# A change to a kernel

A Trainium2 kernel in raw Bass for eight cores. Each change is traced through the code before it is run; then its result is given, and at the end why.

## The inputs

The reference program's inputs, by name, type and shape, before any split over the cores:

~~~text
dense_ctx: float32 [512, 16]
ids: int32 [512, 64]
tbl_0: float32 [12500, 16]
tbl_1: float32 [1000, 16]
tbl_2: float32 [1000, 16]
tbl_3: float32 [125000, 16]
tbl_4: float32 [12500, 16]
tbl_5: float32 [1250, 16]
tbl_6: float32 [12500, 16]
tbl_7: float32 [125000, 16]
tbl_8: float32 [1000, 16]
tbl_9: float32 [1250, 16]
tbl_10: float32 [125000, 16]
tbl_11: float32 [12500, 16]
tbl_12: float32 [1250, 16]
tbl_13: float32 [125000, 16]
tbl_14: float32 [1250, 16]
tbl_15: float32 [1000, 16]
tbl_16: float32 [1250, 16]
tbl_17: float32 [1250, 16]
tbl_18: float32 [12500, 16]
tbl_19: float32 [1000, 16]
tbl_20: float32 [12500, 16]
tbl_21: float32 [12500, 16]
tbl_22: float32 [12500, 16]
tbl_23: float32 [125000, 16]
tbl_24: float32 [1250, 16]
tbl_25: float32 [12500, 16]
tbl_26: float32 [125000, 16]
tbl_27: float32 [1000, 16]
tbl_28: float32 [1250, 16]
tbl_29: float32 [1000, 16]
tbl_30: float32 [125000, 16]
tbl_31: float32 [1250, 16]
tbl_32: float32 [125000, 16]
tbl_33: float32 [12500, 16]
tbl_34: float32 [125000, 16]
tbl_35: float32 [1000, 16]
tbl_36: float32 [1250, 16]
tbl_37: float32 [1000, 16]
tbl_38: float32 [12500, 16]
tbl_39: float32 [12500, 16]
tbl_40: float32 [1250, 16]
tbl_41: float32 [125000, 16]
tbl_42: float32 [125000, 16]
tbl_43: float32 [12500, 16]
tbl_44: float32 [1250, 16]
tbl_45: float32 [1000, 16]
tbl_46: float32 [12500, 16]
tbl_47: float32 [125000, 16]
tbl_48: float32 [12500, 16]
tbl_49: float32 [1000, 16]
tbl_50: float32 [125000, 16]
tbl_51: float32 [12500, 16]
tbl_52: float32 [12500, 16]
tbl_53: float32 [1000, 16]
tbl_54: float32 [12500, 16]
tbl_55: float32 [1250, 16]
tbl_56: float32 [1000, 16]
tbl_57: float32 [1000, 16]
tbl_58: float32 [1000, 16]
tbl_59: float32 [1250, 16]
tbl_60: float32 [12500, 16]
tbl_61: float32 [1250, 16]
tbl_62: float32 [1250, 16]
tbl_63: float32 [1000, 16]
W_top1: float32 [400, 512]
b_top1: float32 [512]
W_top2: float32 [512, 256]
b_top2: float32 [256]
W_top3: float32 [256, 1]
L0_rec_W0: float32 [4096, 128]
L0_rec_W1: float32 [8192, 128]
L0_rec_W2: float32 [8192, 128]
~~~

## The kernel

This version passes the check below. Parts that the changes do not touch are left out, as marked.

~~~python
from contextlib import ExitStack
import numpy as np
import concourse.bass as bass
from concourse import mybir
ALU = mybir.AluOpType
ACT = mybir.ActivationFunctionType
AX = mybir.AxisListType
F32 = mybir.dt.float32
F32R = mybir.dt.float32r
I32 = mybir.dt.int32
CORES = 8
P = 128
B = 512
S = B // CORES
F = 64
D = 16
N = 128
TS = P // D
TILES = S // TS
H1, H2 = 512, 256
BLOCK = 32
GROUPS = [[0], [1], [2, 3], [4, 5], [6, 7]]
NG = len(GROUPS)
GROUP_OF = {t: g for g, tiles in enumerate(GROUPS) for t in tiles}
WIDE = max(len(tiles) for tiles in GROUPS) * P
WIDTH = [len(tiles) * P for tiles in GROUPS]
LOOKUPS = [len(tiles) * TS // 2 for tiles in GROUPS]
LOOKUP0 = [sum(LOOKUPS[:g]) for g in range(NG)]
TURN = 4
NT0 = BLOCK // 2 + 1
WARMUP = 9
TURN_LEAD = 2
TURNED = [1, 2, 3, 4, 8, 12, 16]
ZBUFS = 9
ZHBUFS = 4
SPLIT = [
    [],
    [],
    [16],
    [9, 10, 11, 12, 13, 14, 15, 16],
    [0, 2, 3, 6, 7, 8, 9, 10, 11, 12, 13, 14, 15, 16],
]
POOL_PRODUCTS = [[] for _ in GROUPS]
SPLITS = [(g, n) for g in range(NG) for n in SPLIT[g]]
SPLIT_INDEX = {gn: e for e, gn in enumerate(SPLITS)}
Z_INDEX = {}
for g in range(NG):
    for n in range(NT0):
        Z_INDEX[g, n] = sum((n in POOL_PRODUCTS[g]) == (m in POOL_PRODUCTS[h]) for h, m in Z_INDEX)
POOL_Z = [sum(len(POOL_PRODUCTS[h]) for h in range(g)) for g in range(NG + 1)]
DVE_Z = [g * NT0 - POOL_Z[g] for g in range(NG + 1)]
QUAD = 4
QUADS = F // QUAD
SLOTS = TILES * QUADS
YBANKS = 5
TMPS = 4
ROLES = [
    "DDFPPDPVPDPPDVPD",
    "FPDPPVPDPDPVPDPD",
    "FDPDPVPDPDPDPDPD",
    "FDPDPVPDPDPDPDPD",
    "FDPDPVPDPDPDPDPD",
    "FDPDPVPDPDPDPDPD",
    "FDPDPDPDPDPDPDDD",
    "FPPDPDPDPDVDVVDD",
]
ROLE = "".join(ROLES)
FIRST_D = [t * QUADS + ROLES[t].index("D") for t in range(TILES)]
ADD_LAG = 3
CHUNKS = 8
CH = F // CHUNKS
AHEAD = 3
WHOLE_QUADS = 11
EARLY = -1
HIGH_AT = [-1, 0, 1, 3, 4, 6, 8, 9]
LOW_AT = [1, 3, 13, 15, 17, 7, 9, 11]
HIGH_ORDER = sorted(range(CHUNKS), key=lambda c: HIGH_AT[c])
LOW_ORDER = sorted(range(CHUNKS), key=lambda c: LOW_AT[c])
# ... lines 79 to 81 left out
def spread(g, head, tail):
    first, last = GROUPS[g - 1][0] * QUADS + head, (GROUPS[g - 1][-1] + 1) * QUADS - tail
    return [first + j * (last - first) // (STEPS - 1) for j in range(STEPS)]
LO_LAG, L0_LAG = 2, 5
STEPS = NT0 + L0_LAG
HEAD = [None, 5, 1, 5, 0]
TAIL = [None, 5, 5, 5, 5]
STEP_SLOT = [None] + [spread(g, HEAD[g], TAIL[g]) for g in range(1, NG)]
POOL_LEAD = 2
POOL_PRODUCTS_AT = {}
for g in range(1, NG):
    for n in POOL_PRODUCTS[g]:
        POOL_PRODUCTS_AT.setdefault(STEP_SLOT[g][n] - POOL_LEAD, []).append((g, n))
W0_HI_SLOT, W0_LO_SLOT = 22, 25
HALVES = 5
HALVES_SLOT = [None] + [GROUPS[g][0] * QUADS - HALVES for g in range(1, NG)]
XT_AT = [None, 4, 1, 5, 0]
XT_SLOT = [None] + [GROUPS[g - 1][0] * QUADS + XT_AT[g] for g in range(1, NG)]
FOLD_SLOTS = [7, 8, 9, 10]
H1_SLOT = 11
G_SLOT = 13
BD_SLOT = 12
SH = S // 2
LIN1_BEFORE = 2
EARLY_FOLD = SLOTS - 2
L2_FROM = 126
L2_STEP = 5
COLS = P // SH
LOOKUP_FROM = {2: 0, 3: 12, 4: 30}
LOOKUP_SLOT = {}
for g in LOOKUP_FROM:
    for k in range(LOOKUPS[g]):
        LOOKUP_SLOT.setdefault(LOOKUP_FROM[g] + k, []).append((g, k))
EARLY_LOOKUPS = [(g, k) for g in range(NG) if g not in LOOKUP_FROM for k in range(LOOKUPS[g])]
def acc_ops():
    ops = [(k, 0, k) for k in range(SLOTS) if ROLE[k] == "D"]
    ops += [(v_slot(k), 1, k) for k in range(SLOTS) if ROLE[k] == "V"]
    return [k for _, _, k in sorted(ops)]
def v_slot(k):
    t = k // QUADS
    return min(k + (ADD_LAG if t < TILES - 1 else 1), (t + 1) * QUADS - 1)
ACC_INDEX = {k: e for e, k in enumerate(acc_ops())}
ACT_QUADS = [k for k in range(SLOTS) if ROLE[k] != "D"]
ACT_INDEX = {k: e for e, k in enumerate(ACT_QUADS)}
SECOND = [t * QUADS + ROLES[t].index("P") for t in range(TILES)]
POOL_QUADS = [k for k in range(SLOTS) if ROLE[k] == "P" and k not in SECOND]
CHAIN = {k: sum(m // QUADS == k // QUADS and m < k for m in POOL_QUADS) % 2 for k in POOL_QUADS}
CHAIN_INDEX = {k: sum(m < k and CHAIN[m] == CHAIN[k] for m in POOL_QUADS) for k in POOL_QUADS}
TMP_QUADS = [k for k in range(SLOTS) if ROLE[k] in "PV" and k not in SECOND]
TMP_INDEX = {k: e for e, k in enumerate(TMP_QUADS)}
CHUNKS_AT = {}
for c in range(CHUNKS):
    CHUNKS_AT.setdefault(min(k for k in range(WHOLE_QUADS, 2 * QUADS) if k % QUADS * QUAD // CH == c), []).append(c)
L2_FIELDS = {s: range(min(F, (s - L2_FROM) * L2_STEP), min(F, (s - L2_FROM + 1) * L2_STEP)) for s in range(L2_FROM, SLOTS)}
L2_LATE = range(min(F, max(0, SLOTS - L2_FROM) * L2_STEP), F)
W2_SLOT, W2_STEP = 34, 3
def accs_by(t):
    return sum(k < t * QUADS for k in ACC_INDEX)
def adds_by(t, chain):
    return sum(k < t * QUADS and CHAIN[k] == chain for k in POOL_QUADS)
def acts_by(t):
    return sum(k < t * QUADS for k in ACT_QUADS)
def tower(nc, tables, ids, mask, mask2, eye, eye2, eye4, w0a, w0b, w1, w2, dense, wt1, wt1d, bt1, wt2, bt2, wt3, y):
    with ExitStack() as ctx:
        def sb(name, shape, dt=F32):
            return ctx.enter_context(nc.sbuf_tensor(name, shape, dt))
        def psum(name, shape):
            return ctx.enter_context(nc.psum_tensor(name, shape, F32))
        def sem(name):
            return ctx.enter_context(nc.semaphore(name))
# ... lines 152 to 162 left out
        xa_turned = sb("xa_turned", [P, TURN - 1, WIDE])
        xb_turned = sb("xb_turned", [P, TURN, WIDE])
        w0 = sb("w0", [P, NT0, N])
        w0_hi = sb("w0_hi", [P, NT0, N], F32R)
        w0_lo = sb("w0_lo", [P, NT0, N], F32R)
        w1_hi = sb("w1_hi", [P, F * N], F32R)
        w1_lo = sb("w1_lo", [P, F * N], F32R)
        w2_sb = sb("w2_sb", [P, F, N])
        gbuf = sb("gbuf", [P, F, S])
        z = sb("z", [P, ZBUFS, WIDE])
        z_hi = sb("z_hi", [P, ZHBUFS, WIDE], F32R)
        z_lo = sb("z_lo", [P, ZHBUFS, WIDE], F32R)
        h0_hi = sb("h0_hi", [P, 2, WIDE], F32R)
        h0_lo = sb("h0_lo", [P, 2, WIDE], F32R)
        xs = sb("xs", [P, TILES, F])
        xs_hi = sb("xs_hi", [P, TILES, F], F32R)
        xs_lo = sb("xs_lo", [P, TILES, F], F32R)
        bd_hi = sb("bd_hi", [P, 2, TS // 2, F], F32R)
        bd_lo = sb("bd_lo", [P, 2, TS // 2, F], F32R)
        acc_d = sb("acc_d", [P, 2, QUAD * N])
        acc_p = sb("acc_p", [P, 2, 2, QUAD * N])
        tmp = sb("tmp", [P, TMPS, QUAD * N])
        h1 = sb("h1", [P, 2, N])
        h1_hi = sb("h1_hi", [P, 2, N], F32R)
# ... lines 187 to 206 left out
        masks_in = sem("masks_in")
        w0_in = [sem("w0_in0"), sem("w0_in1"), sem("w0_in2")]
        w0_sum = [sem("w0_sum0"), sem("w0_sum1"), sem("w0_sum2")]
        w0_hi_ready = sem("w0_hi_ready")
        w0_lo_ready = sem("w0_lo_ready")
        w1_in = [sem(f"w1_in{c}") for c in range(CHUNKS)]
        w1_hi_ready = sem("w1_hi_ready")
        w1_lo_ready = sem("w1_lo_ready")
        w2_in = sem("w2_in")
# ... lines 216 to 219 left out
        base_in = [None, None] + [sem(f"base_in{g}") for g in range(2, NG)]
        turned = sem("turned")
        z_ready = sem("z_ready")
        z_pool = sem("z_pool")
        z_used = sem("z_used")
        z_hi_ready = sem("z_hi_ready")
        z_lo_ready = sem("z_lo_ready")
        h0_whole_ready = sem("h0_whole_ready")
        h0_hi_ready = sem("h0_hi_ready")
        h0_lo_ready = sem("h0_lo_ready")
# ... lines 230 to 236 left out
        y_ready = sem("y_ready")
        act_quad = sem("act_quad")
        acc_half = sem("acc_half")
        pool_add = [sem("pool_add0"), sem("pool_add1")]
        fold = sem("fold")
        bd_ready = sem("bd_ready")
        g_ready = sem("g_ready")
# ... lines 244 to 267 left out
        W0_PARTS = [(1, 6), (6, 11), (11, NT0 - 1)]
# ... lines 269 to 275 left out
        TOP_LOADED = 16 * len(top_loads)
        block = ctx.enter_context(nc.Block())
        def raw_cols(g, rows):
            k = LOOKUP0[g]
            return raw[rows, k:k + LOOKUPS[g], :].rearrange("p k d -> p (k d)")
        def base_pieces(g):
            half, buf = WIDTH[g] // 2, g % 2
            pieces = []
            for h in range(2):
                cols, r0 = slice(h * half, (h + 1) * half), h * F
                pieces += [(xa[0:F, buf, cols], raw_cols(g, slice(r0, r0 + F))),
                           (xb[0:F, buf, cols], raw_cols(g, slice(r0, r0 + F))),
                           (xa[F:P, buf, cols], raw_cols(g, slice(r0, r0 + F))),
                           (xb[F:F + BLOCK, buf, cols], raw_cols(g, slice(r0 + BLOCK, r0 + F))),
                           (xb[F + BLOCK:P, buf, cols], raw_cols(g, slice(r0, r0 + BLOCK)))]
            return pieces
        def wait_product(engine, g, n):
            if n in POOL_PRODUCTS[g]:
                engine.wait_ge(z_pool, Z_INDEX[g, n] + 1)
            else:
                engine.wait_ge(z_ready, Z_INDEX[g, n] + 1)
        def make_product(engine, nc_engine, g, n, done):
            a, b = (0, TURN) if n == NT0 - 1 else (n // TURN, n % TURN)
            cols, zi = slice(0, WIDTH[g]), g * NT0 + n
            if n > 0 or g > 0:
                engine.wait_ge(turned, g * len(TURNED) + sum(m <= n for m in TURNED))
            if zi >= ZBUFS:
                engine.wait_ge(z_used, zi - ZBUFS + 1)
            in_a = xa_turned[:, a - 1, cols] if a else xa[:, g % 2, cols]
            in_b = xb_turned[:, b - 1, cols] if b else xb[:, g % 2, cols]
            nc_engine.tensor_tensor(z[:, zi % ZBUFS, cols], in_a, in_b, ALU.mult).then_inc(done, 1)
        def wait_base(engine, g):
            if g == 0:
                engine.wait_ge(base_act, 5)
                engine.wait_ge(base_dve, 5)
            elif g == 1:
                engine.wait_ge(base1_act, 10)
            else:
                engine.wait_ge(base_in[g], 16 * 10)
        def every_other_pair(ap, odd):
            return ap.rearrange("p (a b m) n -> p a b (m n)", b=2, m=2)[:, :, odd, :]
        def quads(sl):
            return sl.rearrange("p (m n) -> p m n", n=N)
        @block.sync
        def _(sp):
            sp.dma_start(ids_sb[:], ids).then_inc(ids_in, 16)
            for part, (a, b) in enumerate(W0_PARTS):
# ... lines 323 to 327 left out
                if part == 0:
                    sp.dma_start(ident[:], eye).then_inc(ident_in, 16)
            for c in range(CHUNKS):
                if c >= AHEAD:
                    sp.wait_ge(w1_in[c - AHEAD], 16)
                sp.dma_start(stage[c], w1[:, c * CH:(c + 1) * CH, :]).then_inc(w1_in[c], 16)
                if c == 0:
                    sp.dma_start(mask_sb[:], mask).then_inc(masks_in, 16)
                    sp.dma_start(half_mask[:], mask2).then_inc(masks_in, 16)
            def bring_base(g):
                sp.wait_ge(looked_up[g], 16 * LOOKUPS[g])
                sp.wait_ge(z_ready, DVE_Z[g - 1])
                if POOL_Z[g - 1] > 0:
                    sp.wait_ge(z_pool, POOL_Z[g - 1])
                sp.wait_ge(xt_ready, g - 1)
                for out, in_ in base_pieces(g):
                    sp.dma_start(out, in_).then_inc(base_in[g], 16)
            bring_base(2)
            sp.wait_ge(y_ready, WHOLE_QUADS)
            sp.wait_ge(w1_hi_ready, CHUNKS)
            sp.wait_ge(w1_lo_ready, len(LOW_ORDER))
            bring_base(3)
            for e, c in enumerate(range(0, F, CH)):
                sp.wait_ge(y_ready, W2_SLOT + e * W2_STEP)
                for odd in range(2):
                    sp.dma_start(every_other_pair(w2_sb[:, c:c + CH, :], odd), every_other_pair(w2[:, c:c + CH, :], odd)).then_inc(w2_in, 16)
            bring_base(4)
            sp.wait_ge(z_used, NG * NT0)
            for out, in_ in top_loads:
                sp.dma_start(out, in_).then_inc(top_in, 16)
            sp.wait_ge(y_in_sbuf, 1)
            sp.dma_start(y, y_sb[:]).then_inc(y_out, 16)
            sp.wait_ge(y_out, 16)
        @block.gpsimd
        def _(pool):
            def lookup(g, k):
                col = LOOKUP0[g] + k
                nc.gpsimd.indirect_dma_start(out=raw[:, col, :], out_offset=None, in_=tables,
                                             in_offset=bass.IndirectOffsetOnAxis(ap=idx[:, col:col + 1], axis=0)
                                             ).then_inc(looked_up[g], 16)
            def block_diagonal(t):
                g = GROUP_OF[t]
                pool.wait_ge(xs_ready, g + 1)
                pool.wait_ge(xs_hi_ready, g + 1)
                if t == GROUPS[g][0]:
                    tiles = slice(t, t + len(GROUPS[g]))
                    nc.gpsimd.tensor_tensor(xs_lo[:, tiles, :], xs[:, tiles, :], xs_hi[:, tiles, :].bitcast(F32),
                                            ALU.subtract).then_inc(xs_lo_ready, 1)
                if t >= 2:
                    pool.wait_ge(g_ready, t - 1)
                pool.wait_ge(xs_lo_ready, g + 1)
                for out, in_ in ((bd_hi, xs_hi), (bd_lo, xs_lo)):
                    nc.gpsimd.tensor_tensor(out[:, t % 2], in_[:, t:t + 1, :].bitcast(F32).to_broadcast([P, TS // 2, F]),
                                            half_mask[:].unsqueeze(2).to_broadcast([P, TS // 2, F]), ALU.mult).then_inc(bd_ready, 1)
            def add(k):
                t = k // QUADS
                chain = CHAIN[k]
                pool.wait_ge(act_quad, ACT_INDEX[k] + 1)
                if CHAIN_INDEX[k] > 0:
                    pool.wait_ge(pool_add[chain], 16 * CHAIN_INDEX[k])
                nc.gpsimd.dma_start(acc_p[:, t % 2, chain, :], tmp[:, TMP_INDEX[k] % TMPS, :], accum_op=ALU.add
                                    ).then_inc(pool_add[chain], 16)
            pool.wait_ge(ids_in, 16)
            nc.gpsimd.tensor_tensor(idx[:], ids_sb[:, 0:S // 2], ids_sb[:, S // 2:].to_broadcast([P, S // 2]), ALU.add).then_inc(idx_ready, 1)
            pool.wait_ge(idx_ready, 1)
            for n, (g, k) in enumerate(EARLY_LOOKUPS):
                if n == LOOKUPS[0]:
                    nc.gpsimd.memset(y_sb[:], 0.0).then_inc(lookups_issued, 1)
                lookup(g, k)
            pool.wait_ge(masks_in, 16 * 2)
            for s in range(SLOTS):
                if s % QUADS == BD_SLOT:
                    block_diagonal(s // QUADS)
                for g, n in POOL_PRODUCTS_AT.get(s, ()):
                    if n == POOL_PRODUCTS[g][0]:
                        wait_base(pool, g)
                    make_product(pool, nc.gpsimd, g, n, z_pool)
                for g, k in LOOKUP_SLOT.get(s, ()):
                    lookup(g, k)
                if s in CHAIN:
                    add(s)
            for g in range(NG):
                pool.wait_ge(looked_up[g], 16 * LOOKUPS[g])
        @block.scalar
        def _(act):
            def copy(out, in_, done):
                nc.scalar.activation(out, in_, ACT.Copy).then_inc(done, 1)
            def w1_high(c):
                act.wait_ge(w1_in[c], 16)
                copy(w1_hi[:, c * CH * N:(c + 1) * CH * N], stage[c].rearrange("p i n -> p (i n)"), w1_hi_ready)
            def high(g):
                act.wait_ge(z_used, (g + 1) * NT0)
                if g >= 2:
                    act.wait_ge(y_ready, (GROUPS[g - 2][-1] + 1) * QUADS)
                copy(h0_hi[:, g % 2, 0:WIDTH[g]], l0acc[:, 0:WIDTH[g]], h0_hi_ready)
            def x_out(g):
                act.wait_ge(xt_ready, g + 1)
                n = len(GROUPS[g])
                tiles, x = slice(GROUPS[g][0], GROUPS[g][0] + n), xt[:, 0:n * F].rearrange("p (t i) -> p t i", i=F)
                copy(xs[:, tiles, :], x, xs_ready)
                act.wait_ge(xs_ready, g + 1)
                copy(xs_hi[:, tiles, :], xs[:, tiles, :], xs_hi_ready)
            def z_high(g, n):
                i = SPLIT_INDEX[g, n]
                wait_product(act, g, n)
                if i >= ZHBUFS:
                    act.wait_ge(z_used, SPLITS[i - ZHBUFS][0] * NT0 + SPLITS[i - ZHBUFS][1] + 1)
                copy(z_hi[:, i % ZHBUFS, 0:WIDTH[g]], z[:, (g * NT0 + n) % ZBUFS, 0:WIDTH[g]], z_hi_ready)
            def scale(k):
                t, q = k // QUADS, k % QUADS
                if ROLE[k] == "F" or k == SECOND[t]:
                    act.wait_ge(xs_ready, GROUP_OF[t] + 1)
                    if t >= 2:
                        act.wait_ge(fold, 4 * (t - 2) + 2)
                    out = acc_p[:, t % 2, 0 if ROLE[k] == "F" else 1, :]
                else:
                    m = TMP_INDEX[k]
                    if m >= TMPS:
                        before = TMP_QUADS[m - TMPS]
                        if ROLE[before] == "P":
                            act.wait_ge(pool_add[CHAIN[before]], 16 * (CHAIN_INDEX[before] + 1))
                        else:
                            act.wait_ge(acc_half, 2 * ACC_INDEX[before] + 2)
                    out = tmp[:, m % TMPS, :]
                act.wait_ge(y_ready, k + 1)
                for m in range(QUAD):
                    i = q * QUAD + m
                    ins = nc.scalar.activation(out[:, m * N:(m + 1) * N], yq[:, k % YBANKS, m * N:(m + 1) * N], ACT.Copy,
                                               scale=xs[:, t, i:i + 1])
                ins.then_inc(act_quad, 1)
            def g_out(t):
                act.wait_ge(g_ready, t + 1)
                for half in range(2 if t < TILES - 1 else 1):
                    s0 = t * TS + half * TS // 2
                    copy(gbuf[:, :, s0:s0 + TS // 2].rearrange("p i s -> p s i"), g_halves[half].rearrange("p (s i) -> p s i", i=F),
                         g_taken)
            def h1_high(t):
                act.wait_ge(fold, 4 * t + 4)
                if t >= 2:
                    act.wait_ge(g_ready, t - 1)
                copy(h1_hi[:, t % 2, :], h1[:, t % 2, :], h1_hi_ready)
            act.wait_ge(looked_up[0], 16 * LOOKUPS[0])
            for out, in_ in base_pieces(0)[1::2]:
                copy(out, in_, base_act)
            x_out(0)
            for e, c in enumerate(HIGH_ORDER):
                if e == HIGH0_AFTER:
                    act.wait_ge(z_used, NT0)
                    copy(h0_whole[:], l0acc[:, 0:P], h0_whole_ready)
                    high(0)
                if HIGH_AT[c] == EARLY:
                    w1_high(c)
            for s in range(SLOTS):
# ... lines 481 to 484 left out
                if s == BASE1_AT:
                    act.wait_ge(looked_up[1], 16 * LOOKUPS[1])
                    for out, in_ in base_pieces(1):
                        copy(out, in_, base1_act)
                if s == W0_HI_SLOT:
                    for part in range(len(W0_PARTS)):
                        act.wait_ge(w0_sum[part], 1)
                    copy(w0_hi[:], w0[:], w0_hi_ready)
                if ROLE[s] != "D":
                    scale(s)
                if t >= 1 and q == H1_SLOT:
                    h1_high(t - 1)
                if t >= 1 and q == G_SLOT + 1:
                    g_out(t - 1)
                for g in range(1, NG):
                    if s == XT_SLOT[g]:
                        x_out(g)
                    for j in range(STEPS):
                        if s == STEP_SLOT[g][j] and j in SPLIT[g]:
                            z_high(g, j)
                    if s == HALVES_SLOT[g]:
                        high(g)
            h1_high(TILES - 1)
            act.wait_ge(l2_ready, 1)
            copy(h2part[:, 0, :], l2_out[0], h2part_ready)
            g_out(TILES - 1)
            act.wait_ge(g_taken_last, 1)
            copy(h1sum[:], small[:, 0:S], h2sum_ready)
            act.wait_ge(l2_ready, 2)
            copy(h2part[:, 1, :], l2_out[1], h2part_ready)
            act.wait_ge(top_in, TOP_LOADED)
            for m in range(0, H1 // P, 2):
                act.wait_ge(lin1, m + 1)
                nc.scalar.activation(hid1[:, m, :], yq[:, m, 0:S], ACT.Relu, bias=bt1_sb[:, m:m + 1]).then_inc(hid1_act, 1)
        @block.vector
        def _(dve):
            def w0_add(part):
                a, b = W0_PARTS[part]
                dve.wait_ge(w0_in[part], 32)
                nc.vector.tensor_tensor(w0[:, a:b, :], w0[:, a:b, :], w0b_sb[:, a - 1:b - 1, :], ALU.add).then_inc(w0_sum[part], 1)
            def w1_low(c):
                cols = slice(c * CH * N, (c + 1) * CH * N)
                dve.wait_ge(w1_hi_ready, HIGH_ORDER.index(c) + 1)
                nc.vector.tensor_tensor(w1_lo[:, cols], stage[c].rearrange("p i n -> p (i n)"), w1_hi[:, cols].bitcast(F32),
                                        ALU.subtract).then_inc(w1_lo_ready, 1)
            def turn(g, n):
                cols = slice(0, WIDTH[g])
                if n < TURN:
                    out, in_, by = xb_turned[:, n - 1, cols], xb[:, g % 2, cols], n
                elif n == NT0 - 1:
                    out, in_, by = xb_turned[:, TURN - 1, cols], xb[:, g % 2, cols], n
                else:
                    out, in_, by = xa_turned[:, n // TURN - 1, cols], xa[:, g % 2, cols], -n
                nc.vector.stream_shuffle(out, in_, [(u + by) % BLOCK for u in range(BLOCK)]).then_inc(turned, 1)
            def product(g, n):
                if n == 0:
                    wait_base(dve, g)
                    if g >= 1 and POOL_Z[g] > 0:
                        dve.wait_ge(z_pool, POOL_Z[g])
                    for first in range(1, TURN_LEAD):
                        turn(g, first)
                if n not in POOL_PRODUCTS[g]:
                    make_product(dve, nc.vector, g, n, z_ready)
                if n + TURN_LEAD in TURNED:
                    turn(g, n + TURN_LEAD)
            def z_low(g, n):
                i, cols = SPLIT_INDEX[g, n], slice(0, WIDTH[g])
                dve.wait_ge(z_hi_ready, i + 1)
                nc.vector.tensor_tensor(z_lo[:, i % ZHBUFS, cols], z[:, (g * NT0 + n) % ZBUFS, cols],
                                        z_hi[:, i % ZHBUFS, cols].bitcast(F32), ALU.subtract).then_inc(z_lo_ready, 1)
            def low(g):
                cols = slice(0, WIDTH[g])
                dve.wait_ge(h0_hi_ready, g + 1)
                nc.vector.tensor_tensor(h0_lo[:, g % 2, cols], l0acc[:, cols], h0_hi[:, g % 2, cols].bitcast(F32),
                                        ALU.subtract).then_inc(h0_lo_ready, 1)
                first = GROUPS[g][0] * TS
                nc.vector.tensor_reduce(h0sum[:, first:first + WIDTH[g] // D], l0acc[:, cols].rearrange("p (s d) -> p s d", d=D),
                                        AX.X, ALU.add).then_inc(h0_summed, 1)
            def h1_low(t):
                dve.wait_ge(h1_hi_ready, t + 1)
                nc.vector.tensor_tensor(h1_lo[:, t % 2, :], h1[:, t % 2, :], h1_hi[:, t % 2, :].bitcast(F32),
                                        ALU.subtract).then_inc(h1_lo_ready, 1)
            def accumulate(k):
                t, q = k // QUADS, k % QUADS
                e, acc = ACC_INDEX[k], acc_d[:, t % 2, :]
                dve.wait_ge(y_ready, k + 1)
                if k == SLOTS - 1:
                    dve.wait_ge(fold, 4 * t + 1)
                if k == FIRST_D[t]:
                    dve.wait_ge(xs_ready, GROUP_OF[t] + 1)
                    if t >= 2:
                        dve.wait_ge(fold, 4 * (t - 1))
                    nc.vector.tensor_tensor(quads(acc), quads(yq[:, k % YBANKS, :]),
                                            xs[:, t, q * QUAD:(q + 1) * QUAD].unsqueeze(2).to_broadcast([P, QUAD, N]),
                                            ALU.mult).then_inc(acc_half, 2)
                    return
                for m in range(QUAD):
                    i, cols = q * QUAD + m, slice(m * N, (m + 1) * N)
                    if m % 2 == 0:
                        dve.wait_ge(acc_half, 2 * e - 1 + m // 2)
                    ins = nc.vector.scalar_tensor_tensor(out=acc[:, cols], in0=yq[:, k % YBANKS, cols], scalar=xs[:, t, i:i + 1],
                                                         in1=acc[:, cols], op0=ALU.mult, op1=ALU.add)
                    if m % 2 == 1:
                        ins.then_inc(acc_half, 1)
            def add(k):
                e, acc = ACC_INDEX[k], acc_d[:, (k // QUADS) % 2, :]
                dve.wait_ge(act_quad, ACT_INDEX[k] + 1)
                dve.wait_ge(acc_half, 2 * e)
                nc.vector.tensor_tensor(acc, acc, tmp[:, TMP_INDEX[k] % TMPS, :], ALU.add).then_inc(acc_half, 2)
            def fold_step(t, step):
                acc = acc_d[:, t % 2, :]
                if step < 2:
                    last = t == TILES - 1
                    if step == 0:
                        dve.wait_ge(acc_half, 2 * (accs_by(t + 1) - last))
                        dve.wait_ge(act_quad, acts_by(t + 1))
                    else:
                        dve.wait_ge(fold, 4 * t + 1)
                        if last:
                            dve.wait_ge(acc_half, 2 * accs_by(t + 1))
                    dve.wait_ge(pool_add[step], 16 * adds_by(t + 1, step))
                    nc.vector.tensor_tensor(acc, acc, acc_p[:, t % 2, step, :], ALU.add).then_inc(fold, 1)
                elif step == 2:
                    dve.wait_ge(fold, 4 * t + 2)
                    nc.vector.tensor_tensor(acc[:, 0:2 * N], acc[:, 0:2 * N], acc[:, 2 * N:4 * N], ALU.add).then_inc(fold, 1)
                else:
                    dve.wait_ge(fold, 4 * t + 3)
                    if t >= 2:
                        dve.wait_ge(g_ready, t - 1)
                    nc.vector.tensor_tensor(h1[:, t % 2, :], acc[:, 0:N], acc[:, N:2 * N], ALU.add).then_inc(fold, 1)
            nc.vector.memset(acc_d[:, 0, :], 0.0).then_inc(warmup_ready, 1)
            nc.vector.memset(ones[:], 1.0).then_inc(ones_ready, 1)
            w0_add(0)
            w0_add(1)
            dve.wait_ge(looked_up[0], 16 * LOOKUPS[0])
            for out, in_ in base_pieces(0)[0::2]:
                nc.vector.tensor_copy(out, in_).then_inc(base_dve, 1)
            for n in range(NT0):
                if n == W0_SUM_AT:
# ... lines 624 to 629 left out
            for s in range(SLOTS):
                t, q = s // QUADS, s % QUADS
                for c in LOW_ORDER:
                    if LOW_AT[c] == s:
                        w1_low(c)
                if s == W0_LO_SLOT:
                    dve.wait_ge(w0_hi_ready, 1)
                    nc.vector.tensor_tensor(w0_lo[:], w0[:], w0_hi[:].bitcast(F32), ALU.subtract).then_inc(w0_lo_ready, 1)
                if ROLE[s] == "D":
                    accumulate(s)
                for k in range(t * QUADS, s + 1):
                    if ROLE[k] == "V" and v_slot(k) == s:
                        add(k)
                if t >= 1 and q in FOLD_SLOTS:
                    fold_step(t - 1, FOLD_SLOTS.index(q))
                if s == EARLY_FOLD:
                    fold_step(TILES - 1, 0)
                if t >= 1 and q == H1_SLOT + 1:
                    h1_low(t - 1)
                for g in range(1, NG):
                    for j in range(STEPS):
                        if s == STEP_SLOT[g][j] and j < NT0:
                            product(g, j)
                        if s == STEP_SLOT[g][j] and j - LO_LAG in SPLIT[g]:
                            z_low(g, j - LO_LAG)
                    if s == HALVES_SLOT[g]:
                        low(g)
            for step in range(1, 4):
                fold_step(TILES - 1, step)
            h1_low(TILES - 1)
            dve.wait_ge(g_ready, TILES)
            s0 = S - TS // 2
            nc.vector.tensor_copy(gbuf[:, :, s0:S].rearrange("p i s -> p s i"), g_halves[1].rearrange("p (s i) -> p s i", i=F)
                                  ).then_inc(g_taken_last, 1)
            dve.wait_ge(h2turned, 1)
            nc.vector.tensor_copy(h2sum[:], h2_out).then_inc(h2sum_ready, 1)
            dve.wait_ge(top_in, TOP_LOADED)
            for m in range(1, H1 // P, 2):
# ... lines 668 to 675 left out
        def _(pe):
            def turn_x(g):
                if g == 1:
                    pe.wait_ge(base1_act, 10)
                elif g > 1:
                    pe.wait_ge(base_in[g], 16 * 10)
                if g > 0:
                    pe.wait_ge(h0_lo_ready, g)
                    pe.wait_ge(h0_summed, g)
                for j in range(len(GROUPS[g])):
                    ins = nc.tensor.transpose(xt[:, j * F:(j + 1) * F], xa[0:F, g % 2, j * P:(j + 1) * P], ident[0:F, 0:F])
                ins.then_inc(xt_ready, 1)
            def contract(g, n):
                zi, out = g * NT0 + n, l0acc[:, 0:WIDTH[g]]
                if n == 0:
                    pe.wait_ge(xs_ready, g + 1)
                first, last = n == 0, n == NT0 - 1
                if n in SPLIT[g]:
                    i = SPLIT_INDEX[g, n]
                    pe.wait_ge(z_lo_ready, i + 1)
                    if i == 0:
                        pe.wait_ge(w0_lo_ready, 1)
                    hi, lo = z_hi[:, i % ZHBUFS, 0:WIDTH[g]], z_lo[:, i % ZHBUFS, 0:WIDTH[g]]
                    nc.tensor.matmul(out, w0_hi[:, n, :], hi, start=first, stop=False)
                    nc.tensor.matmul(out, w0_lo[:, n, :], hi, start=False, stop=False)
                    nc.tensor.matmul(out, w0_hi[:, n, :], lo, start=False, stop=last).then_inc(z_used, 1)
                else:
                    wait_product(pe, g, n)
                    nc.tensor.matmul(out, w0[:, n, :], z[:, zi % ZBUFS, 0:WIDTH[g]], start=first, stop=last).then_inc(z_used, 1)
            def bank_free(k):
                if ROLE[k] == "D":
                    pe.wait_ge(acc_half, 2 * ACC_INDEX[k] + 2)
                else:
                    pe.wait_ge(act_quad, ACT_INDEX[k] + 1)
            def l2_free():
                pe.wait_ge(h0_summed, NG)
                pe.wait_ge(xs_ready, NG)
                pe.wait_ge(w2_in, 32 * CHUNKS)
                pe.wait_ge(g_taken, TILES)
            def quad(k):
# ... lines 716 to 737 left out
            def layer2(half, i):
                rows = slice(i % COLS * SH, (i % COLS + 1) * SH)
                ins = nc.tensor.matmul(l2_out[half][rows, :], gbuf[:, i, half * SH:(half + 1) * SH], w2_sb[:, i, :],
                                       start=(i < COLS), stop=(i >= F - COLS))
                if i == F - 1:
                    ins.then_inc(l2_ready, 1)
            def h2_turn(half):
                pe.wait_ge(h2part_ready, half + 1)
                ins = nc.tensor.matmul(h2_out[:, half * SH:(half + 1) * SH], h2part[:, half, :], ident4[:], start=True, stop=True)
                if half == 1:
                    ins.then_inc(h2turned, 1)
            def lin1_h1(m):
                nc.tensor.matmul(yq[:, m, 0:S], wt1_sb[:, 1, m * P:(m + 1) * P], h1sum[:], start=False, stop=False)
# ... lines 751 to 799 left out
            def lin1_first(m):
                bank_free(SLOTS - 1 - (SLOTS - 1 - m) % YBANKS)
                cols = slice(m * P, (m + 1) * P)
                nc.tensor.matmul(yq[:, m, 0:S], wt1_sb[:, 0, cols], h0sum[:], start=True, stop=False)
                nc.tensor.matmul(yq[:, m, 0:S], wt1d_sb[:, cols], dense_t[:], start=False, stop=False)
# ... lines 805 to 837 left out
def kernel(**inputs):
# ... lines 839 to 844 left out
    part, tile = np.arange(P)[:, None], np.arange(NT0)[None, :]
# ... lines 846 to 848 left out
    first = BLOCK * np.array([0, 1, 0, 1])[quadrant] + (row - by_a) % BLOCK
    second = BLOCK * np.array([0, 1, 1, 0])[quadrant] + (row + by_b) % BLOCK
    w0 = a["L0_rec_W0"]
    def by_rows(w, rows):
        return np.ascontiguousarray(w.reshape(-1, rows, w.shape[-1]).transpose(1, 0, 2))
# ... lines 854 to 877 left out
    args = [nc.dram_tensor(n, x.shape, mybir.dt.from_np(x.dtype), kind="ExternalInput").ap() for n, x in maps[0].items()]
    args.append(nc.dram_tensor("y_dram", (1, S), F32, kind="ExternalOutput").ap())
# ... lines 880 to 883 left out
~~~

## The check

Each version is built for the chip and then run in the instruction-level simulator with its race detector on. The run must end, and the outputs must be finite and agree with the reference within bounds. A version can fail by a data race, a semaphore race, a deadlock, NaN or inf, wrong values, a read of memory that it has not written, or a refusal by the build. The simulator fills memory that was never written with NaN and refuses most reads of bytes that still belong to an earlier tile. The race detector takes semaphore waits and drains, with what follows from them, as order. Queue order serves between TensorE's matmuls and transposes, except in the row-tile case below; on another engine it does not order a compute instruction's write after an earlier compute instruction's read, whatever the distance. It also counts as data races, when nothing orders them, two engines on one PSUM bank and 32-partition quadrant, reads included; two matmuls from different row tiles of one tiling mode into one bank and quadrant; and two Pool instructions in which different Q7 cores both read or both write the same 16 partitions, the cores being counted from each operand's start partition. A wait on an engine's compute instruction covers its earlier compute instructions. Most reads of SBUF or PSUM bytes last written under another tensor's name are refused, padding included.

## Change 1, to the kernel above

~~~diff
--- before.py
+++ after.py
@@ -31,39 +31,23 @@
 WARMUP = 9
 TURN_LEAD = 2
 TURNED = [1, 2, 3, 4, 8, 12, 16]
-ZBUFS = 9
-ZHBUFS = 4
-SPLIT = [
-    [],
-    [],
-    [16],
-    [9, 10, 11, 12, 13, 14, 15, 16],
-    [0, 2, 3, 6, 7, 8, 9, 10, 11, 12, 13, 14, 15, 16],
-]
-POOL_PRODUCTS = [[] for _ in GROUPS]
-SPLITS = [(g, n) for g in range(NG) for n in SPLIT[g]]
-SPLIT_INDEX = {gn: e for e, gn in enumerate(SPLITS)}
-Z_INDEX = {}
-for g in range(NG):
-    for n in range(NT0):
-        Z_INDEX[g, n] = sum((n in POOL_PRODUCTS[g]) == (m in POOL_PRODUCTS[h]) for h, m in Z_INDEX)
-POOL_Z = [sum(len(POOL_PRODUCTS[h]) for h in range(g)) for g in range(NG + 1)]
-DVE_Z = [g * NT0 - POOL_Z[g] for g in range(NG + 1)]
+ZBUFS = 13
 QUAD = 4
 QUADS = F // QUAD
 SLOTS = TILES * QUADS
 YBANKS = 5
-TMPS = 4
+TMPS = 6
 ROLES = [
-    "DDFPPDPVPDPPDVPD",
-    "FPDPPVPDPDPVPDPD",
-    "FDPDPVPDPDPDPDPD",
-    "FDPDPVPDPDPDPDPD",
-    "FDPDPVPDPDPDPDPD",
-    "FDPDPVPDPDPDPDPD",
-    "FDPDPDPDPDPDPDDD",
-    "FPPDPDPDPDVDVVDD",
+    "DDPPPDPPDPPDVPDP",
+    "PDPPDPPDPVPDPPDP",
+    "PDPDPPDPPDVPDPPD",
+    "PDPDPPDPPDVPDPPD",
+    "PDPDPPDPPDVPDPPD",
+    "PDPDPPDPPDVPDPPD",
+    "PDPDPDPDPDPDPDPD",
+    "PPPDPPDPVDVVDDVD",
 ]
+ACCS = 3
 ROLE = "".join(ROLES)
 FIRST_D = [t * QUADS + ROLES[t].index("D") for t in range(TILES)]
 ADD_LAG = 3
@@ -82,36 +66,32 @@
 def spread(g, head, tail):
     first, last = GROUPS[g - 1][0] * QUADS + head, (GROUPS[g - 1][-1] + 1) * QUADS - tail
     return [first + j * (last - first) // (STEPS - 1) for j in range(STEPS)]
-LO_LAG, L0_LAG = 2, 5
+L0_LAG = 3
 STEPS = NT0 + L0_LAG
 HEAD = [None, 5, 1, 5, 0]
 TAIL = [None, 5, 5, 5, 5]
 STEP_SLOT = [None] + [spread(g, HEAD[g], TAIL[g]) for g in range(1, NG)]
-POOL_LEAD = 2
-POOL_PRODUCTS_AT = {}
-for g in range(1, NG):
-    for n in POOL_PRODUCTS[g]:
-        POOL_PRODUCTS_AT.setdefault(STEP_SLOT[g][n] - POOL_LEAD, []).append((g, n))
-W0_HI_SLOT, W0_LO_SLOT = 22, 25
 HALVES = 5
 HALVES_SLOT = [None] + [GROUPS[g][0] * QUADS - HALVES for g in range(1, NG)]
 XT_AT = [None, 4, 1, 5, 0]
 XT_SLOT = [None] + [GROUPS[g - 1][0] * QUADS + XT_AT[g] for g in range(1, NG)]
-FOLD_SLOTS = [7, 8, 9, 10]
-H1_SLOT = 11
-G_SLOT = 13
+FOLD_SLOTS = [5, 6, 7, 8, 9]
+FOLDS = len(FOLD_SLOTS)
+H1_SLOT = 10
+G_SLOT = 15
 BD_SLOT = 12
 SH = S // 2
 LIN1_BEFORE = 2
-EARLY_FOLD = SLOTS - 2
+EARLY_FOLD_SLOT, EARLY_FOLDS = SLOTS - 2, 2
 L2_FROM = 126
 L2_STEP = 5
 COLS = P // SH
-LOOKUP_FROM = {2: 0, 3: 12, 4: 30}
+LOOKUP_FROM = {3: 6, 4: 32}
+LOOKUP_STEP = 2
 LOOKUP_SLOT = {}
 for g in LOOKUP_FROM:
     for k in range(LOOKUPS[g]):
-        LOOKUP_SLOT.setdefault(LOOKUP_FROM[g] + k, []).append((g, k))
+        LOOKUP_SLOT.setdefault(LOOKUP_FROM[g] + LOOKUP_STEP * k, []).append((g, k))
 EARLY_LOOKUPS = [(g, k) for g in range(NG) if g not in LOOKUP_FROM for k in range(LOOKUPS[g])]
 def acc_ops():
     ops = [(k, 0, k) for k in range(SLOTS) if ROLE[k] == "D"]
@@ -123,18 +103,19 @@
 ACC_INDEX = {k: e for e, k in enumerate(acc_ops())}
 ACT_QUADS = [k for k in range(SLOTS) if ROLE[k] != "D"]
 ACT_INDEX = {k: e for e, k in enumerate(ACT_QUADS)}
-SECOND = [t * QUADS + ROLES[t].index("P") for t in range(TILES)]
-POOL_QUADS = [k for k in range(SLOTS) if ROLE[k] == "P" and k not in SECOND]
-CHAIN = {k: sum(m // QUADS == k // QUADS and m < k for m in POOL_QUADS) % 2 for k in POOL_QUADS}
+FIRST_P = [[t * QUADS + q for q in range(QUADS) if ROLES[t][q] == "P"][0:ACCS] for t in range(TILES)]
+DIRECT = {k: j for first in FIRST_P for j, k in enumerate(first)}
+POOL_QUADS = [k for k in range(SLOTS) if ROLE[k] == "P" and k not in DIRECT]
+CHAIN = {k: sum(m // QUADS == k // QUADS and m < k for m in POOL_QUADS) % ACCS for k in POOL_QUADS}
 CHAIN_INDEX = {k: sum(m < k and CHAIN[m] == CHAIN[k] for m in POOL_QUADS) for k in POOL_QUADS}
-TMP_QUADS = [k for k in range(SLOTS) if ROLE[k] in "PV" and k not in SECOND]
+TMP_QUADS = [k for k in range(SLOTS) if ROLE[k] in "PV" and k not in DIRECT]
 TMP_INDEX = {k: e for e, k in enumerate(TMP_QUADS)}
 CHUNKS_AT = {}
 for c in range(CHUNKS):
     CHUNKS_AT.setdefault(min(k for k in range(WHOLE_QUADS, 2 * QUADS) if k % QUADS * QUAD // CH == c), []).append(c)
 L2_FIELDS = {s: range(min(F, (s - L2_FROM) * L2_STEP), min(F, (s - L2_FROM + 1) * L2_STEP)) for s in range(L2_FROM, SLOTS)}
 L2_LATE = range(min(F, max(0, SLOTS - L2_FROM) * L2_STEP), F)
-W2_SLOT, W2_STEP = 34, 3
+W2_SLOT, W2_STEP, W2_LATE = 34, 5, 5
 def accs_by(t):
     return sum(k < t * QUADS for k in ACC_INDEX)
 def adds_by(t, chain):
@@ -163,15 +144,11 @@
         xa_turned = sb("xa_turned", [P, TURN - 1, WIDE])
         xb_turned = sb("xb_turned", [P, TURN, WIDE])
         w0 = sb("w0", [P, NT0, N])
-        w0_hi = sb("w0_hi", [P, NT0, N], F32R)
-        w0_lo = sb("w0_lo", [P, NT0, N], F32R)
         w1_hi = sb("w1_hi", [P, F * N], F32R)
         w1_lo = sb("w1_lo", [P, F * N], F32R)
         w2_sb = sb("w2_sb", [P, F, N])
         gbuf = sb("gbuf", [P, F, S])
         z = sb("z", [P, ZBUFS, WIDE])
-        z_hi = sb("z_hi", [P, ZHBUFS, WIDE], F32R)
-        z_lo = sb("z_lo", [P, ZHBUFS, WIDE], F32R)
         h0_hi = sb("h0_hi", [P, 2, WIDE], F32R)
         h0_lo = sb("h0_lo", [P, 2, WIDE], F32R)
         xs = sb("xs", [P, TILES, F])
@@ -180,7 +157,7 @@
         bd_hi = sb("bd_hi", [P, 2, TS // 2, F], F32R)
         bd_lo = sb("bd_lo", [P, 2, TS // 2, F], F32R)
         acc_d = sb("acc_d", [P, 2, QUAD * N])
-        acc_p = sb("acc_p", [P, 2, 2, QUAD * N])
+        acc_p = sb("acc_p", [P, 2, ACCS, QUAD * N])
         tmp = sb("tmp", [P, TMPS, QUAD * N])
         h1 = sb("h1", [P, 2, N])
         h1_hi = sb("h1_hi", [P, 2, N], F32R)
@@ -207,8 +184,6 @@
         masks_in = sem("masks_in")
         w0_in = [sem("w0_in0"), sem("w0_in1"), sem("w0_in2")]
         w0_sum = [sem("w0_sum0"), sem("w0_sum1"), sem("w0_sum2")]
-        w0_hi_ready = sem("w0_hi_ready")
-        w0_lo_ready = sem("w0_lo_ready")
         w1_in = [sem(f"w1_in{c}") for c in range(CHUNKS)]
         w1_hi_ready = sem("w1_hi_ready")
         w1_lo_ready = sem("w1_lo_ready")
@@ -220,10 +195,7 @@
         base_in = [None, None] + [sem(f"base_in{g}") for g in range(2, NG)]
         turned = sem("turned")
         z_ready = sem("z_ready")
-        z_pool = sem("z_pool")
         z_used = sem("z_used")
-        z_hi_ready = sem("z_hi_ready")
-        z_lo_ready = sem("z_lo_ready")
         h0_whole_ready = sem("h0_whole_ready")
         h0_hi_ready = sem("h0_hi_ready")
         h0_lo_ready = sem("h0_lo_ready")
@@ -237,7 +209,7 @@
         y_ready = sem("y_ready")
         act_quad = sem("act_quad")
         acc_half = sem("acc_half")
-        pool_add = [sem("pool_add0"), sem("pool_add1")]
+        pool_add = [sem(f"pool_add{j}") for j in range(ACCS)]
         fold = sem("fold")
         bd_ready = sem("bd_ready")
         g_ready = sem("g_ready")
@@ -290,10 +262,7 @@
                            (xb[F + BLOCK:P, buf, cols], raw_cols(g, slice(r0, r0 + BLOCK)))]
             return pieces
         def wait_product(engine, g, n):
-            if n in POOL_PRODUCTS[g]:
-                engine.wait_ge(z_pool, Z_INDEX[g, n] + 1)
-            else:
-                engine.wait_ge(z_ready, Z_INDEX[g, n] + 1)
+            engine.wait_ge(z_ready, g * NT0 + n + 1)
         def make_product(engine, nc_engine, g, n, done):
             a, b = (0, TURN) if n == NT0 - 1 else (n // TURN, n % TURN)
             cols, zi = slice(0, WIDTH[g]), g * NT0 + n
@@ -336,9 +305,7 @@
                     sp.dma_start(half_mask[:], mask2).then_inc(masks_in, 16)
             def bring_base(g):
                 sp.wait_ge(looked_up[g], 16 * LOOKUPS[g])
-                sp.wait_ge(z_ready, DVE_Z[g - 1])
-                if POOL_Z[g - 1] > 0:
-                    sp.wait_ge(z_pool, POOL_Z[g - 1])
+                sp.wait_ge(z_ready, (g - 1) * NT0)
                 sp.wait_ge(xt_ready, g - 1)
                 for out, in_ in base_pieces(g):
                     sp.dma_start(out, in_).then_inc(base_in[g], 16)
@@ -347,11 +314,12 @@
             sp.wait_ge(w1_hi_ready, CHUNKS)
             sp.wait_ge(w1_lo_ready, len(LOW_ORDER))
             bring_base(3)
-            for e, c in enumerate(range(0, F, CH)):
+            for e in range(2 * CHUNKS):
+                if e == W2_LATE:
+                    bring_base(4)
+                c = e // 2 * CH
                 sp.wait_ge(y_ready, W2_SLOT + e * W2_STEP)
-                for odd in range(2):
-                    sp.dma_start(every_other_pair(w2_sb[:, c:c + CH, :], odd), every_other_pair(w2[:, c:c + CH, :], odd)).then_inc(w2_in, 16)
-            bring_base(4)
+                sp.dma_start(every_other_pair(w2_sb[:, c:c + CH, :], e % 2), every_other_pair(w2[:, c:c + CH, :], e % 2)).then_inc(w2_in, 16)
             sp.wait_ge(z_used, NG * NT0)
             for out, in_ in top_loads:
                 sp.dma_start(out, in_).then_inc(top_in, 16)
@@ -398,10 +366,6 @@
             for s in range(SLOTS):
                 if s % QUADS == BD_SLOT:
                     block_diagonal(s // QUADS)
-                for g, n in POOL_PRODUCTS_AT.get(s, ()):
-                    if n == POOL_PRODUCTS[g][0]:
-                        wait_base(pool, g)
-                    make_product(pool, nc.gpsimd, g, n, z_pool)
                 for g, k in LOOKUP_SLOT.get(s, ()):
                     lookup(g, k)
                 if s in CHAIN:
@@ -427,19 +391,13 @@
                 copy(xs[:, tiles, :], x, xs_ready)
                 act.wait_ge(xs_ready, g + 1)
                 copy(xs_hi[:, tiles, :], xs[:, tiles, :], xs_hi_ready)
-            def z_high(g, n):
-                i = SPLIT_INDEX[g, n]
-                wait_product(act, g, n)
-                if i >= ZHBUFS:
-                    act.wait_ge(z_used, SPLITS[i - ZHBUFS][0] * NT0 + SPLITS[i - ZHBUFS][1] + 1)
-                copy(z_hi[:, i % ZHBUFS, 0:WIDTH[g]], z[:, (g * NT0 + n) % ZBUFS, 0:WIDTH[g]], z_hi_ready)
             def scale(k):
                 t, q = k // QUADS, k % QUADS
-                if ROLE[k] == "F" or k == SECOND[t]:
+                if k in DIRECT:
                     act.wait_ge(xs_ready, GROUP_OF[t] + 1)
                     if t >= 2:
-                        act.wait_ge(fold, 4 * (t - 2) + 2)
-                    out = acc_p[:, t % 2, 0 if ROLE[k] == "F" else 1, :]
+                        act.wait_ge(fold, FOLDS * (t - 2) + ACCS)
+                    out = acc_p[:, t % 2, DIRECT[k], :]
                 else:
                     m = TMP_INDEX[k]
                     if m >= TMPS:
@@ -462,7 +420,7 @@
                     copy(gbuf[:, :, s0:s0 + TS // 2].rearrange("p i s -> p s i"), g_halves[half].rearrange("p (s i) -> p s i", i=F),
                          g_taken)
             def h1_high(t):
-                act.wait_ge(fold, 4 * t + 4)
+                act.wait_ge(fold, FOLDS * t + FOLDS)
                 if t >= 2:
                     act.wait_ge(g_ready, t - 1)
                 copy(h1_hi[:, t % 2, :], h1[:, t % 2, :], h1_hi_ready)
@@ -486,24 +444,19 @@
                     act.wait_ge(looked_up[1], 16 * LOOKUPS[1])
                     for out, in_ in base_pieces(1):
                         copy(out, in_, base1_act)
-                if s == W0_HI_SLOT:
-                    for part in range(len(W0_PARTS)):
-                        act.wait_ge(w0_sum[part], 1)
-                    copy(w0_hi[:], w0[:], w0_hi_ready)
+                for g in range(1, NG):
+                    if s == XT_SLOT[g] + 1:
+                        x_out(g)
                 if ROLE[s] != "D":
                     scale(s)
                 if t >= 1 and q == H1_SLOT:
                     h1_high(t - 1)
-                if t >= 1 and q == G_SLOT + 1:
-                    g_out(t - 1)
+                if t >= 2 and q == 0:
+                    g_out(t - 2)
                 for g in range(1, NG):
-                    if s == XT_SLOT[g]:
-                        x_out(g)
-                    for j in range(STEPS):
-                        if s == STEP_SLOT[g][j] and j in SPLIT[g]:
-                            z_high(g, j)
                     if s == HALVES_SLOT[g]:
                         high(g)
+            g_out(TILES - 2)
             h1_high(TILES - 1)
             act.wait_ge(l2_ready, 1)
             copy(h2part[:, 0, :], l2_out[0], h2part_ready)
@@ -539,19 +492,11 @@
             def product(g, n):
                 if n == 0:
                     wait_base(dve, g)
-                    if g >= 1 and POOL_Z[g] > 0:
-                        dve.wait_ge(z_pool, POOL_Z[g])
                     for first in range(1, TURN_LEAD):
                         turn(g, first)
-                if n not in POOL_PRODUCTS[g]:
-                    make_product(dve, nc.vector, g, n, z_ready)
+                make_product(dve, nc.vector, g, n, z_ready)
                 if n + TURN_LEAD in TURNED:
                     turn(g, n + TURN_LEAD)
-            def z_low(g, n):
-                i, cols = SPLIT_INDEX[g, n], slice(0, WIDTH[g])
-                dve.wait_ge(z_hi_ready, i + 1)
-                nc.vector.tensor_tensor(z_lo[:, i % ZHBUFS, cols], z[:, (g * NT0 + n) % ZBUFS, cols],
-                                        z_hi[:, i % ZHBUFS, cols].bitcast(F32), ALU.subtract).then_inc(z_lo_ready, 1)
             def low(g):
                 cols = slice(0, WIDTH[g])
                 dve.wait_ge(h0_hi_ready, g + 1)
@@ -569,11 +514,11 @@
                 e, acc = ACC_INDEX[k], acc_d[:, t % 2, :]
                 dve.wait_ge(y_ready, k + 1)
                 if k == SLOTS - 1:
-                    dve.wait_ge(fold, 4 * t + 1)
+                    dve.wait_ge(fold, FOLDS * t + EARLY_FOLDS)
                 if k == FIRST_D[t]:
                     dve.wait_ge(xs_ready, GROUP_OF[t] + 1)
                     if t >= 2:
-                        dve.wait_ge(fold, 4 * (t - 1))
+                        dve.wait_ge(fold, FOLDS * (t - 1))
                     nc.vector.tensor_tensor(quads(acc), quads(yq[:, k % YBANKS, :]),
                                             xs[:, t, q * QUAD:(q + 1) * QUAD].unsqueeze(2).to_broadcast([P, QUAD, N]),
                                             ALU.mult).then_inc(acc_half, 2)
@@ -593,22 +538,19 @@
                 nc.vector.tensor_tensor(acc, acc, tmp[:, TMP_INDEX[k] % TMPS, :], ALU.add).then_inc(acc_half, 2)
             def fold_step(t, step):
                 acc = acc_d[:, t % 2, :]
-                if step < 2:
-                    last = t == TILES - 1
-                    if step == 0:
-                        dve.wait_ge(acc_half, 2 * (accs_by(t + 1) - last))
-                        dve.wait_ge(act_quad, acts_by(t + 1))
-                    else:
-                        dve.wait_ge(fold, 4 * t + 1)
-                        if last:
-                            dve.wait_ge(acc_half, 2 * accs_by(t + 1))
+                if step < ACCS:
+                    late = t == TILES - 1 and step < EARLY_FOLDS
+                    dve.wait_ge(acc_half, 2 * (accs_by(t + 1) - late))
+                    dve.wait_ge(act_quad, acts_by(t + 1))
+                    if step > 0:
+                        dve.wait_ge(fold, FOLDS * t + step)
                     dve.wait_ge(pool_add[step], 16 * adds_by(t + 1, step))
                     nc.vector.tensor_tensor(acc, acc, acc_p[:, t % 2, step, :], ALU.add).then_inc(fold, 1)
-                elif step == 2:
-                    dve.wait_ge(fold, 4 * t + 2)
+                elif step == ACCS:
+                    dve.wait_ge(fold, FOLDS * t + step)
                     nc.vector.tensor_tensor(acc[:, 0:2 * N], acc[:, 0:2 * N], acc[:, 2 * N:4 * N], ALU.add).then_inc(fold, 1)
                 else:
-                    dve.wait_ge(fold, 4 * t + 3)
+                    dve.wait_ge(fold, FOLDS * t + step)
                     if t >= 2:
                         dve.wait_ge(g_ready, t - 1)
                     nc.vector.tensor_tensor(h1[:, t % 2, :], acc[:, 0:N], acc[:, N:2 * N], ALU.add).then_inc(fold, 1)
@@ -632,9 +574,6 @@
                 for c in LOW_ORDER:
                     if LOW_AT[c] == s:
                         w1_low(c)
-                if s == W0_LO_SLOT:
-                    dve.wait_ge(w0_hi_ready, 1)
-                    nc.vector.tensor_tensor(w0_lo[:], w0[:], w0_hi[:].bitcast(F32), ALU.subtract).then_inc(w0_lo_ready, 1)
                 if ROLE[s] == "D":
                     accumulate(s)
                 for k in range(t * QUADS, s + 1):
@@ -642,19 +581,18 @@
                         add(k)
                 if t >= 1 and q in FOLD_SLOTS:
                     fold_step(t - 1, FOLD_SLOTS.index(q))
-                if s == EARLY_FOLD:
-                    fold_step(TILES - 1, 0)
+                if s == EARLY_FOLD_SLOT:
+                    for step in range(EARLY_FOLDS):
+                        fold_step(TILES - 1, step)
                 if t >= 1 and q == H1_SLOT + 1:
                     h1_low(t - 1)
                 for g in range(1, NG):
                     for j in range(STEPS):
                         if s == STEP_SLOT[g][j] and j < NT0:
                             product(g, j)
-                        if s == STEP_SLOT[g][j] and j - LO_LAG in SPLIT[g]:
-                            z_low(g, j - LO_LAG)
                     if s == HALVES_SLOT[g]:
                         low(g)
-            for step in range(1, 4):
+            for step in range(EARLY_FOLDS, FOLDS):
                 fold_step(TILES - 1, step)
             h1_low(TILES - 1)
             dve.wait_ge(g_ready, TILES)
@@ -690,18 +628,8 @@
                 if n == 0:
                     pe.wait_ge(xs_ready, g + 1)
                 first, last = n == 0, n == NT0 - 1
-                if n in SPLIT[g]:
-                    i = SPLIT_INDEX[g, n]
-                    pe.wait_ge(z_lo_ready, i + 1)
-                    if i == 0:
-                        pe.wait_ge(w0_lo_ready, 1)
-                    hi, lo = z_hi[:, i % ZHBUFS, 0:WIDTH[g]], z_lo[:, i % ZHBUFS, 0:WIDTH[g]]
-                    nc.tensor.matmul(out, w0_hi[:, n, :], hi, start=first, stop=False)
-                    nc.tensor.matmul(out, w0_lo[:, n, :], hi, start=False, stop=False)
-                    nc.tensor.matmul(out, w0_hi[:, n, :], lo, start=False, stop=last).then_inc(z_used, 1)
-                else:
-                    wait_product(pe, g, n)
-                    nc.tensor.matmul(out, w0[:, n, :], z[:, zi % ZBUFS, 0:WIDTH[g]], start=first, stop=last).then_inc(z_used, 1)
+                wait_product(pe, g, n)
+                nc.tensor.matmul(out, w0[:, n, :], z[:, zi % ZBUFS, 0:WIDTH[g]], start=first, stop=last).then_inc(z_used, 1)
             def bank_free(k):
                 if ROLE[k] == "D":
                     pe.wait_ge(acc_half, 2 * ACC_INDEX[k] + 2)
~~~

### Trace

1. Hunks in order.
   - Constants: `ZBUFS` 9→13, `TMPS` 4→6, a new `ROLES` without "F", `ACCS = 3`. `SPLIT`, `POOL_PRODUCTS` and the z indices go.
   - Slots: `L0_LAG` 5→3, so `STEPS` is 20. There are five `FOLD_SLOTS`, `H1_SLOT` 10, `G_SLOT` 15, `EARLY_FOLD_SLOT = SLOTS - 2` with `EARLY_FOLDS = 2`. Lookups of group 2 become early; the others step by 2.
   - `FIRST_P`, `DIRECT` and `CHAIN` modulo 3 replace `SECOND`. `W2_STEP` is 5 and `W2_LATE` is new.
   - Buffers: `w0_hi/lo` and `z_hi/lo` go; `acc_p` gains a third plane. Their semaphores go; `pool_add` has three entries.
   - SP: w2 goes out as 16 single DMAs, with `bring_base(4)` at e = 5.
   - Pool: product calls go.
   - ACT: `z_high` goes, `scale` uses `DIRECT`, `x_out` moves to `XT_SLOT + 1`, `g_out(t - 2)` moves to q = 0, with `g_out(TILES - 2)` after the loop.
   - DVE: `z_low` and the w0 split go; `fold_step` has five steps, two of them early for the last tile.
   - PE: `contract` becomes one matmul.

2. Space and removed names. Per partition, w0_hi/lo freed 2·17·128·4 = 17408 bytes and z_hi/lo 2·4·256·4 = 8192. Added are z 4·1024 = 4096, acc_p 4096 and tmp 4096. The footprint shrinks. The removed semaphores lose their printed waits together with their increments.

3. z ring. `wait_product` waits for g·17+n+1 on `z_ready`; every product is now on DVE and increments it once, in order. `make_product` waits `z_used >= zi - 12` from zi = 13; for zi = 84 it waits 72, so product 71, the former owner of slot 84 % 13 = 6, has been used. The ring holds.

4. Is `acc_p` seeded before the Pool adds? Tile 0 is "DDPPPDPPDPPDVPDP": `FIRST_P` = 2, 3, 4, so DIRECT = 0, 1, 2. `POOL_QUADS` are 6, 7, 9, 10, 13, 15 on chains 0, 1, 2, 0, 1, 2. `add(6)` waits `act_quad >= ACT_INDEX[6] + 1`, and that covers ACT's earlier direct writes. Tile 7 has P at 0, 1, 2, 4, 5, 7, one add per chain. For reuse at t >= 2, `act.wait_ge(fold, FOLDS * (t - 2) + ACCS)` covers the three folds that read that half, and they had waited for the chain DMAs. Each add on a chain waits for the chain's full count before it, so partial increments of two DMAs cannot mix.

5. tmp. Six slots; the writer waits on the quad six `TMP_QUADS` earlier, through `pool_add` if that was P and `acc_half` if V. Both counts mean the reader has completed.

6. contract lag in group 1. `spread(1, 5, 5)` runs 5 to 11: slot 5 + 6j//19. `product(1, 0)` is at j = 0, slot 5; `contract(1, 0)` is at j = 3, slot 5 + 18//19 = 5. DVE at slot 5 runs `accumulate(5)` first (role D), which waits `y_ready >= 6`. If PE contracted before `quad(5)` in that slot, the two would wait on each other. The PE loop is in left-out lines, so this stays undecided. For n = 1, the slots are 5 and 6; group 2 spans 10 slots over 19 steps, so three steps always move at least one slot.

7. x_out at `XT_SLOT + 1`: for group 1, ACT slot 5; it needs PE's transpose of slot 4. `contract(1, 0)` waits `xs_ready >= 2`, for which ACT needs only quads up to 4. No cycle comes from this move.

8. g_out. `g_out(t - 2)` at ACT slot 16t needs `g_ready >= t - 1`. If `g_product(t - 2)` is at slot 16(t - 1) + 15, that lies before PE's slot 16t. `l2_free` needs `g_taken >= 8`, which `g_out(0)` to `g_out(3)` give at two each, the last at ACT slot 80, well before 126. g_product itself is left out.

9. SP. Sixteen w2 DMAs give 256 = `32 * CHUNKS`. The last waits `y_ready >= 34 + 75 = 109`. `bring_base(4)` before e = 5 waits `z_ready >= 51`, reached when group 2's products end near slot 27, and lookups of group 4 issued by slot 46. No blockage.

10. Early fold of the last tile. SLOTS = 128, so `EARLY_FOLD_SLOT` is 126. `fold_step(7, 0)` executes
   `late = t == TILES - 1 and step < EARLY_FOLDS` → 1, and
   `dve.wait_ge(acc_half, 2 * (accs_by(t + 1) - late))`.
   How many operations on `acc_d` has DVE issued by then? Each quad D or V adds 2 to `acc_half`: the first by `.then_inc(acc_half, 2)`, later ones by two single increments, `add` by 2. D plus V per tile: 7, 6, 7, 7, 7, 7, 8, 10, so N = 59 and the wait is for 116.

11. Which operations remain after slot 126? Tile 7 is "PPPDPPDPVDVVDDVD": D at 3, 6, 9, 12, 13, 15 and V at 8, 10, 11, 14. `v_slot` uses lag 1 in the last tile: quad 120 goes to 121, 122 to 123, 123 to 124, and 126 to `min(127, 127)` = 127. So `accumulate(127)` and `add(126)` both belong to slot 127. At slot 126 the role is V, no accumulate runs, and no V has slot 126, since quad 125 is D. Only 57 operations have been issued, giving `acc_half` at most 114.

12. Does anything else raise `acc_half` to 116? The printed increments are DVE's `accumulate` and `add`, and DVE itself stands at the wait. The two missing operations come later in its own stream, and `accumulate(127)` further demands `fold >= FOLDS * 7 + 2` = 37, which needs both early folds. The former string "FPPDPDPDPDVDVVDD" had V at 10, 12, 13 (last slot 126) and D at 14, leaving only quad 127 open, so subtracting one matched there. With the new string two remain open while `late` still subtracts one.

13. Consequences: `fold` stops at 35, ACT's `h1_high(7)` waits for 40, and y is never stored. DVE waits on its own future instructions under every schedule.

14. Weighing. The stall at slot 126 is certain from printed lines; the slot 5 concern depends on the unseen PE loop, and would also be a hang. No race, uninitialised read or illegal operand was found on the way. The forecast is a deadlock, with DVE held at `acc_half >= 116` while only 114 can arrive.

Verdict before the run: it deadlocks (chance of passing: 3 in 100).

### Result

The version deadlocked.

~~~text
DeadlockException: Deadlock detected!
simulate(): machine quiescent with 5 timeline(s) still parked — deadlock:
  Core 0: DVE waits for an instruction of its own.
  Core 0: DVE is stuck at I-1880 (EventSemaphore, just before kernel.py:548): acc_half (Sem151) is 114 and must be >= 116. DVE I-1891 (TensorScalarPtr, kernel.py:530) would add 1, but comes 7 instructions after this wait, on the same engine; 2 more instructions would add to it.
  Core 0: PE is stuck at I-2802 (EventSemaphore, just before kernel.py:690): h1_hi_ready (Sem147) is 7 and must be >= 8. ACT I-1053 (Activation, kernel.py:378) would add 1, but comes 1 instruction after I-1052, where ACT is stuck.
  Core 0: ACT is stuck at I-1052 (EventSemaphore, just before kernel.py:378): fold (Sem155) is 35 and must be >= 40. DVE I-1881 (TensorTensor, kernel.py:548) would add 1, but comes 1 instruction after I-1880, where DVE is stuck; 4 more instructions would add to it.
  Core 0: SP is stuck at I-162 (DMACopy, kernel.py:327): y_in_sbuf (Sem170) is 0 and must be >= 1. DVE I-1922 (TensorCopy, kernel.py:612) would add 1, but comes 25 instructions after I-1880, where DVE is stuck.
  Core 0: PL is stuck at I-2937 (EventSemaphore): barrier_Pool_Activation_PE_DVE_SP_gather (Sem96) is 0 and must be >= 4. ACT I-2928 (Drain, just after kernel.py:471) would add 1, but comes 10 instructions after I-1052, where ACT is stuck; 3 more instructions would add to it.
~~~

## Trying a fix

Steps 10 to 12 found this fault: DVE I-1880 is the `acc_half` wait of `fold_step(7, 0)`, 114 against 116. `late` must equal the operations behind `EARLY_FOLD_SLOT`, here two. Deriving that count from the slots keeps the new `ROLES` and both early folds.

~~~diff
--- before.py
+++ after.py
@@ -540,5 +540,7 @@
                 acc = acc_d[:, t % 2, :]
                 if step < ACCS:
-                    late = t == TILES - 1 and step < EARLY_FOLDS
+                    late = 0
+                    if t == TILES - 1 and step < EARLY_FOLDS:
+                        late = sum((v_slot(k) if ROLE[k] == "V" else k) > EARLY_FOLD_SLOT for k in ACC_INDEX)
                     dve.wait_ge(acc_half, 2 * (accs_by(t + 1) - late))
                     dve.wait_ge(act_quad, acts_by(t + 1))
~~~

Both early folds now wait for 114, which the run reached. `accumulate(127)` still waits for `fold` 37, `add(126)` for `acc_half` 116, and the third fold for 118, so the buffer stays ordered. ACT had finished every `scale` and Pool stood at the closing barrier, so neither holds the folds. The risk is a second fault in the left-out tail of PE and DVE that the stall hid. Chance of passing: 88 in 100.

The patched version passed the check.

The run confirms that both early folds pass with `late` counted from the slots, and that the tail behind them holds no second fault in the check; it was not run on a chip. The patch cures the fault and gives up nothing: the new `ROLES` and two early folds stay. `if k == SLOTS - 1:` still assumes that quad 127 is the first operation left open, which a later role string could break.

## Why change 1 failed

The deciding rule comes from code and message: an engine cannot pass a wait that only its own later instructions can meet. A chip would hang too, since no other printed increment of `acc_half` exists.

Before the change, quad 126 was D and the last V was quad 125, whose add fell in slot 126 ahead of the early fold. That placement alone made the literal subtraction of one correct.

The trace in hindsight. Steps 10 to 12 decided it, and they hold.

Step 9 is inexact in "group 2's products end near slot 27": the last product is j = 16, slot 17 + 160//19 = 25; slot 27 is j = 19. Its conclusion stands.

Step 6 left the slot 5 order open because the PE loop is unseen; the run reached tile 7, so no hang arose there. Steps 7 and 8 also leaned on unseen PE placement (`turn_x`, `g_product`), and the run got past those places. The patched version keeps the same slots and passed.

To carry over. When the role string of the last tile changes, recount which `acc_half` operations are issued by the early fold's slot, `v_slot` delays included, and compare that with the number subtracted in the wait.
